# Two attention layers with a capacity-bound and a routed expert FFN

A Trainium2 kernel in raw Bass, and a series of changes to it. Each change is traced through the code, then its result is given.

One Python list, `plan`, orders the work over the 8 batches and two layers, and each engine walks it and issues only the items that belong to it. PE writes eight PSUM banks, ACT and DVE copy results out, Pool masks, normalises and issues the indirect DMAs, and SP moves rows and weights. `lay` records for every bank use which use came before it, `released` gives the semaphore count that frees that use, and `filled` gives the count that marks a bank as full. The first layer's expert FFNs run as one item after step `FFN_AFTER`. The second layer's experts run as the `moe` item after step `MOE_AFTER`: Pool has by then scattered the tokens into `xs` in the `scat` items, SP loads them in groups of `GRP` tiles, PE, ACT and DVE process 39 tiles, and Pool scatters the answers into `yt`, from which SP fills `Y`.

## The inputs

The reference program's inputs, by name, type and shape:

~~~text
L0_attn_x: float32 [8, 256, 128]
L0_attn_Wq: float32 [128, 128]
L0_attn_bq: float32 [128]
L0_attn_Wk: float32 [128, 128]
L0_attn_bk: float32 [128]
L0_attn_Wv: float32 [128, 128]
L0_attn_bv: float32 [128]
L0_attn_Wo: float32 [128, 128]
L0_attn_bo: float32 [128]
L0_ffn_Wr: float32 [128, 8]
L0_ffn_W1: float32 [8, 128, 512]
L0_ffn_b1: float32 [8, 512]
L0_ffn_W2: float32 [8, 512, 128]
L0_ffn_b2: float32 [8, 128]
L1_attn_Wq: float32 [128, 128]
L1_attn_bq: float32 [128]
L1_attn_Wk: float32 [128, 32]
L1_attn_bk: float32 [32]
L1_attn_Wv: float32 [128, 32]
L1_attn_bv: float32 [32]
L1_attn_Wo: float32 [128, 128]
L1_attn_bo: float32 [128]
L1_ffn_ln_scale: float32 [128]
L1_ffn_ln_bias: float32 [128]
L1_ffn_router_w: float32 [8, 128]
L1_ffn_router_b: float32 [8]
L1_ffn_up_w: float32 [8, 512, 128]
L1_ffn_up_b: float32 [8, 512]
L1_ffn_down_w: float32 [8, 128, 512]
L1_ffn_down_b: float32 [8, 128]
~~~

## The kernel

This version passes the check below. Parts that the changes do not touch are left out, as marked.

~~~python
from contextlib import ExitStack
import numpy as np
import concourse.bass as bass
from concourse import mybir
F32 = mybir.dt.float32
F32R = mybir.dt.float32r
BF16 = mybir.dt.bfloat16
U32 = mybir.dt.uint32
ALU = mybir.AluOpType
ACT = mybir.ActivationFunctionType
AX = mybir.AxisListType
P = 128
NB, T, C = 8, 256, 128
NT = NB * T // P
TPB = T // P
NH, HD = 16, 8
NKV = 4
E0, H0 = 8, 512
CAP = int(T / E0 * 1.25)
NSLOT = E0 * CAP
GCH = [(0, 3), (3, 3), (6, 2)]
E1, H1 = 8, 512
HC = H0 // P
EPS = 1e-5
I32 = mybir.dt.int32
NTILE = (NT * P * 2 - E1) // P + E1
NROW = NTILE * P
GRP = 4
NGRP = (NTILE + GRP - 1) // GRP
SCALE = float(HD) ** -0.5
NEG = -1e30
NSTK = 3
NV = 3
WARM = [(), ()]
QK_ROWS, ST_ROWS = 96, 104
KS = 4
CO_ID, CO_MASK, CO_TRI, CO_ONE = 0, P, 2 * P, 3 * P
CO_C, CO_S = 4 * P, 4 * P + T
CO_I8 = 4 * P + 2 * T
CO_IN = CO_I8 + E0
CO_SEL = CO_IN + CAP
CO_THR = CO_SEL + 4
CO_PRE = CO_THR + NT
CO_J = CO_PRE + E1 * E1
CO_STEP = CO_J + NTILE
CO_BQ = CO_STEP + E1
CO_B1 = CO_BQ + 6
CO_B2 = CO_B1 + E0 * HC
CO_RW = CO_B2 + E0
CO_LN = CO_RW + E1
CO_TOK = CO_LN + 2
CO_DUMP = CO_TOK + NT
CO_UB = CO_DUMP + NTILE
NCONST = CO_UB + 2 * (KS + 16) + KS + 4 + 4 + HC
def constants(w):
    t = np.zeros((P, NCONST), np.float32)
    r, c = np.arange(P)[:, None], np.arange(P)[None, :]
    t[:, CO_ID:CO_ID + P] = r == c
    t[:, CO_MASK:CO_MASK + P] = np.where(c > r, NEG, 0.0)
    t[:, CO_TRI:CO_TRI + P] = r < c
    t[:, CO_ONE:CO_ONE + P] = 1.0
    inv = (np.float32(1.0) / np.float32(10000.0) ** (np.arange(0, HD, 2, dtype=np.float32) / np.float32(HD))).astype(np.float32)
# ... lines 63 to 77 left out
    t[:, CO_STEP:CO_STEP + E1] = np.append(np.diff(home), 0)
    t[:, CO_BQ], t[:, CO_BQ + 1] = w["L0_attn_bq"], w["L0_attn_bk"]
    for a in range(2):
        t[:, CO_BQ + 2 + a] = halves(w["L1_attn_bq"], a)
        t[0:NKV * HD, CO_BQ + 4 + a] = halves(w["L1_attn_bk"], a)
    t[:, CO_B1:CO_B1 + E0 * HC] = w["L0_ffn_b1"].reshape(E0 * HC, P).T
    t[:, CO_B2:CO_B2 + E0] = w["L0_ffn_b2"].T
    t[:, CO_RW:CO_RW + E1] = w["L1_ffn_router_w"].T
    t[:, CO_LN], t[:, CO_LN + 1] = w["L1_ffn_ln_scale"], w["L1_ffn_ln_bias"]
    t[:, CO_TOK:CO_TOK + NT] = 1 + 2 * (P * np.arange(NT)[None, :] + np.arange(P)[:, None])
    t[:, CO_DUMP:CO_UB] = 1 + 2 * NT * P + P * np.arange(NTILE)[None, :] + np.arange(P)[:, None]
    for e in range(E1):
        t[:, CO_UB + home[e]:CO_UB + home[e] + HC] = w["L1_ffn_up_b"][e].reshape(HC, P).T
    return t
def halves(x, a):
    x = x.reshape(x.shape[:-1] + (-1, 1, HD // 2, 2))[..., a]
    return np.concatenate([x, x], axis=-2).reshape(x.shape[:-3] + (-1,))
def layer_weights(w):
    q1, k1 = w["L1_attn_Wq"], w["L1_attn_Wk"]
    return [np.concatenate([w["L0_attn_Wq"], w["L0_attn_Wk"], w["L0_attn_Wv"], w["L0_attn_Wo"], w["L0_ffn_Wr"]], axis=1),
            np.concatenate([halves(q1, 0), halves(q1, 1), halves(k1, 0), halves(k1, 1), w["L1_attn_Wv"], w["L1_attn_Wo"]],
                           axis=1)]
def expert_home(e):
    return (e // 3) * (KS + 16) + KS + 4 + 4 * (e % 3)
def down_biases(w):
    t = np.zeros((1, NSTK * (KS + 16), C // 4), np.float32)
    for e in range(E1):
        t[0, expert_home(e):expert_home(e) + 4] = w["L1_ffn_down_b"][e].reshape(4, C // 4)
    return t.reshape(1, -1)
PE_MASK = 10
FFN_AFTER, MOE_AFTER = 2, 14
YC_AT = (43, 45, 47, 49, 53, 56, 60, 64)
def attention_plan():
    plan = []
    for t in range(2 * NB + 3):
        a, b, c, d = (divmod(x, NB) if 0 <= x < 2 * NB else None for x in (t, t - 1, t - 2, t - 3))
        g, e = (x if 0 <= x < NB else None for x in (t - 3, t - 4))
        def add(kind, batch, *rest):
            if batch is not None:
                plan.append((kind, *batch, *rest))
        def ffn0(kind, batch, *rest):
            if batch is not None:
                plan.append((kind, 0, batch, *rest))
        def layer1(kind, batch):
            if batch is not None:
                plan.append((kind, 1, batch))
        for u in range(12):
# ... lines 125 to 165 left out
            if t == NB + 4 and u == 3:
                plan.append(("rank",))
            if t == NB + 4 and u == 4:
                plan.append(("slots",))
            if t == NB + 4 and u == 7:
                plan.append(("homes",))
            if t == NB + 4 and u == 10:
                plan.append(("gate1",))
            at = 12 * (t - NB - 4) + u
            if 5 <= at < 35:
                plan.append(("scat", at - 5))
            if at in (33, 34):
                plan.append(("scat", at - 3))
            if at in YC_AT:
                plan.append(("yc", YC_AT.index(at)))
            if u == 4:
                layer1("py", e)
                ffn0("disp", g)
                ffn0("gm", g)
            if u == 5:
                add("ott", d)
                layer1("po", e)
# ... lines 188 to 195 left out
                add("pv", c, 0)
                ffn0("gt", g, 0)
                ffn0("gte", g, 0)
            if u == 9:
                add("pv", c, 1)
                layer1("px", e)
                ffn0("gt", g, 1)
                ffn0("gte", g, 1)
            if u == 10:
                add("ocp", c, 0)
                layer1("pl", e)
            if u == 11:
                add("pv", c, 2)
        if t == FFN_AFTER:
            plan.append(("ffn",))
        if t == MOE_AFTER:
            plan.append(("moe",))
    return plan
def nat_unit(v):
    return (0, range(2 * v, 2 * v + 2)) if v < 2 else (1, range(v - 2, v - 1))
UP_BANKS, TURN_BANKS, DOWN_BANKS = ("N0", "N1", "S0"), ("M0", "S1"), ("P0", "M1")
FFN_BANKS = "N0 N1 S0 S1 M0 M1".split()
MOE_BANKS = UP_BANKS + TURN_BANKS + DOWN_BANKS
def bank_uses(item):
    kind = item[0]
    if kind == "xt":
        return [("N0 N1 S0 S1".split()[item[1] % 4], item)]
    if kind == "lg":
        return [("P0", item)]
    if kind == "cum":
# ... lines 226 to 259 left out
INPUTS = [
# ... lines 261 to 265 left out
DIRECT = ["L0_attn_x", "L0_attn_bv", "L0_attn_bo", "L0_ffn_W1", "L0_ffn_W2", "L1_attn_bv", "L1_attn_bo",
          "L1_ffn_router_b"]
def build(nc, w, table, wp_d, moe_d, b2_d, out):
    ctx = ExitStack()
    with ctx:
        def sb(name, shape, dt=F32):
            return ctx.enter_context(nc.sbuf_tensor(name, shape, dt))
        def sem(name):
            return ctx.enter_context(nc.semaphore(name))
        def dram(name, shape):
            return nc.dram_tensor(name, shape, F32, kind="Internal").ap()
        X = sb("X", [P, NT, C])
        XI = sb("XI", [P, NT, C + 1])
        XN = XI[:, :, 0:C]
        XT = sb("XT", [P, NT * P])
        K = sb("consts", [P, NCONST])
# ... lines 282 to 284 left out
        WP = [sb(f"WP{L}", [P, x.shape[1]]) for L, x in enumerate(wp_d)]
# ... lines 286 to 290 left out
        WkAB = WP[1][:, 2 * C:2 * C + 64].rearrange("c (j n) -> c j n", j=2)
        bcol = K[:, CO_BQ:CO_BQ + 6]
        bvb = [sb(f"bvb{L}", [P, C]) for L in range(2)]
        bob = [sb(f"bob{L}", [P, C]) for L in range(2)]
        b1T, b2T = K[:, CO_B1:CO_B1 + E0 * HC], K[:, CO_B2:CO_B2 + E0]
        upb = K[:, CO_UB:NCONST]
        ucol = [sb(f"ucol{i}", [P, HC]) for i in range(2)]
        B2 = sb("B2", [P, NSTK * (KS + 16), C // 4])
        EI = sb("EI", [P, 3, GRP], U32)
        aside, early = sb("aside", [P, GRP]), sb("early", [P, 1])
        rw, lns, lnb = K[:, CO_RW:CO_RW + E1], K[:, CO_LN:CO_LN + 1], K[:, CO_LN + 1:CO_LN + 2]
        rwS, rwB = sb("rwS", [P, E1]), sb("rwB", [P, E1])
        rbb = sb("rbb", [P, E1])
        rc = sb("rc", [P, 2, E1])
        stats = sb("stats", [P, NT, 6])
        mv = sb("mv", [P, NT, 2])
        vpe = sb("vpe", [P, NT])
        rstd = sb("rstd", [P, NT])
        mhalf = sb("mhalf", [P, NT])
        stats2, mv2 = sb("stats2", [P, NT, 6]), sb("mv2", [P, NT, 2])
        rstd2 = sb("rstd2", [P, NT])
        XQ = sb("XQ", [P, 4, T], F32R)
        ROT = [sb(f"ROT{i}", [P, 4, T]) for i in range(2)]
        with ExitStack() as under:
            STK = [under.enter_context(nc.sbuf_tensor(f"STK{i}", [P, KS + 16, T], F32R)) for i in range(NSTK)]
        EW = sb("EW", [P, NSTK * (KS + 16), T])
        NM = [sb(f"NM{i}", [P, 2, TPB, NH // 2]) for i in range(2)]
        MS = [sb(f"MS{i}", [NH // 2, 2, T], F32R) for i in range(2)]
        PT = sb("PT", [P, 4, 3, 512])
        VA = [sb(f"VA{i}", [P, TPB, NH, 32]) for i in range(NV)]
        OT = sb("OT", [P, 4 * T])
        rcp = sb("rcp", [P, TPB, NH])
        ON = sb("ON", [P, TPB, C])
        ONT = sb("ONT", [P, T])
# ... lines 325 to 338 left out
        LATE = sb("LATE", [P, 8448])
        def late(at, n):
            return LATE[:, at:at + n]
        ys = late(0, 3 * P).rearrange("p (k c) -> p k c", k=3)
        F_H = [late(1280 * i, HC * NSLOT) for i in range(2)]
        GT = [late(2560 + 768 * i, 768).rearrange("p (k t) -> p k t", k=3) for i in range(2)]
        xd = late(4096, NB * NSLOT).rearrange("p (b e n) -> p b e n", b=NB, e=E0)
        DM = late(6656, TPB * NSLOT).rearrange("p (q e n) -> p q e n", q=TPB, e=E0)
        GM = late(7296, TPB * NSLOT).rearrange("p (q e n) -> p q e n", q=TPB, e=E0)
        F_W = [ROT[i][:, :, :].rearrange("p a t -> p (a t)") for i in range(2)]
# ... lines 349 to 354 left out
        Y = late(0, NT * 2 * C).rearrange("p (i k c) -> p i k c", k=2, c=C)
        E_W1 = [late(2048 + 512 * i, 512) for i in range(2)]
        E_W2 = [late(3072 + 512 * i, 512) for i in range(2)]
        E_X = [late(4096 + GRP * (C + 1) * i, GRP * (C + 1)).rearrange("p (j c) -> p j c", c=C + 1) for i in range(2)]
        E_H = [late(5128 + 512 * i, 512) for i in range(2)]
        E_Y = [late(6152 + C * i, C) for i in range(4)]
        E_XT = [late(6664 + P * i, P) for i in range(2)]
        names = "N0 N1 S0 S1 P0 P1 M0 M1".split()
        bank = {n: ctx.enter_context(nc.psum_tensor(f"ps_{n}", [P, 512], F32)) for n in names}
        scr = [[dram(f"scr{L}_{b}", (2, P, 3, T)) for b in range(NB)] for L in range(2)]
        xs, yt = dram("xs", (NROW, C + 1)), dram("yt", (1 + 2 * NT * P + NROW, C))
        scm = [[[dram(f"scm{L}_{b}_{h}", (NH // 2, 2, T)) for h in range(2)] for b in range(NB)] for L in range(2)]
        full = {n: sem(f"full_{n}") for n in names}
        x0_in, x_in, k_in, w_in, wo_in, f_in = (sem(n) for n in ("x0_in", "x_in", "k_in", "w_in", "wo_in", "f_in"))
        const_ok, id_in, mv0_ok, rstd0_ok = sem("const_ok"), sem("id_in"), sem("mv0_ok"), sem("rstd0_ok")
        va_ok, zero_ok, ones_ok = sem("va_ok"), sem("zero_ok"), sem("ones_ok")
        mv_ok, rstd_ok, xn_ok, xt_ok = sem("mv_ok"), sem("rstd_ok"), sem("xn_ok"), sem("xt_ok")
        xbo_ok = sem("xbo_ok")
        dstep = sem("dstep")
        pstep = sem("pstep")
# ... lines 375 to 407 left out
        def seq(L, b):
            return L * NB + b
        def released(use):
# ... lines 411 to 418 left out
                return cum_ok, 1
            if kind in ("lg", "cum", "rcon"):
                return {"lg": (lg_ok, 1), "cum": (key_ok, 1), "rcon": (rc_ok, 1)}[kind]
            L, b, n = use[1], use[2], seq(use[1], use[2])
            if kind == "nat":
                return nm_ok, 12 * n + use[3] + 1
            if kind == "st":
                return exp_ok, 12 * n + 3 * use[3] + use[4] + 1
            if kind == "o":
                return ocp_ok, 2 * n + use[3] + 1
            if kind == "otr":
                return on_ok, 2 * n + use[3] + 1
            if kind == "qk":
                return (qlo_ok, n + 1) if L == 0 else (rot_ok, b + 1)
            if kind == "mxt":
                return mlo_ok, 2 * n + use[3] + 1
            if kind == "gt":
                return gt_ok, 2 * b + use[3] + 1
            if kind in ("py", "po", "px", "pl"):
                return {"py": ys_ok, "po": x2_ok, "px": xt_ok, "pl": lg1_ok}[kind], b + 1
            return {"ott": (ont_ok, n + 1), "proj": (x1_ok, n + 1), "val": (val_ok, n + 1), "dsm": (xd_ok, b + 1)}[kind]
# ... lines 440 to 443 left out
        def lay(plan):
            for item in plan:
                for n, use in bank_uses(item):
                    if (n, use) in filled:
                        continue
                    before[n, use] = last_use.get(n)
                    last_use[n] = use
                    if use[0] in ("moe", "ffn"):
                        continue
                    if use[0] == "o":
                        filled[n, use] = pv_ok, 4 * seq(use[1], use[2]) + 2 * use[3] + 2
                    else:
                        count[n] += 1
                        filled[n, use] = full[n], count[n]
        lay(prologue + plan)
        def await_free(eng, n, use):
            if before[n, use] is not None:
                eng.wait_ge(*released(before[n, use]))
        def await_full(eng, n, use):
            eng.wait_ge(*filled[n, use])
        x_d = w["L0_attn_x"].rearrange("b (q p) c -> p (b q) c", p=P)
        out_d = out.rearrange("b (q p) c -> p (b q) c", p=P)
# ... lines 466 to 471 left out
        def _(sp):
# ... lines 473 to 475 left out
            def stack(L, b):
# ... lines 477 to 485 left out
                if n >= NSTK:
                    await_full(sp, "S1", ("st", *back(L, b, NSTK), 3, 2))
                else:
                    sp.wait_ge(zero_ok, n + 1)
# ... lines 490 to 512 left out
            def attention(plan):
                for item in plan:
                    if item[0] == "stack":
                        stack(*item[1:])
                    if item[0] == "mrow":
                        mrow(*item[1:])
            def ffn():
                with sp.Fori(2, E0 - 1, 2) as e0:
                    for i in range(2):
                        sp.wait_ge(y_full, e0 + (i - 1))
                        sp.dma_start(F_W[i][:, 0:H0], w["L0_ffn_W1"][bass.ds(e0 + i, 1)].rearrange("a p n -> (a p) n"))\
                          .then_inc(fw_in[i], 16)
                        sp.dma_start(F_W[i][:, H0:].rearrange("p (m c) -> p m c", m=HC),
                                     w["L0_ffn_W2"][bass.ds(e0 + i, 1)].rearrange("a (m p) c -> p (a m) c", p=P))\
                          .then_inc(fw_in[i], 16)
            def load_group(g):
                n = min(GRP, NTILE - GRP * g)
                if g >= 2:
                    sp.wait_ge(et_full, GRP * (g - 1))
                sp.dma_start(E_X[g % 2][:, 0:n, :],
                             xs[P * GRP * g:P * (GRP * g + n)].rearrange("(j p) c -> p j c", p=P)).then_inc(xs_in[g % 2], 16)
            def answers(tc):
                sp.dma_start(Y[:, 4 * tc:4 * tc + 4].rearrange("p i k c -> p i (k c)"),
                             yt[1:1 + 2 * NT * P].rearrange("(i p k) c -> p i (k c)", p=P, k=2)[:, 4 * tc:4 * tc + 4])\
                  .then_inc(back_in[tc], 16)
            def moe():
                sp.wait_ge(scat_w, 16 * 2 * NT)
                for g in range(NGRP):
                    load_group(g)
                for i in range(4):
                    sp.wait_ge(yt_w[i], 16 * ((NTILE - i + 3) // 4))
                for tc in range(4):
                    answers(tc)
            first = plan.index(("stack", 0, 0)) + 1
            attention(plan[:first])
            for e in range(2):
                sp.dma_start(F_W[e][:, 0:H0], w["L0_ffn_W1"][e]).then_inc(fw_in[e], 16)
                sp.dma_start(F_W[e][:, H0:].rearrange("p (m c) -> p m c", m=HC),
                             w["L0_ffn_W2"][e].rearrange("(m p) c -> p m c", p=P)).then_inc(fw_in[e], 16)
            at, to = plan.index(("ffn",)), plan.index(("moe",))
            attention(plan[first:at])
            ffn()
            sp.wait_ge(va_ok, NV)
            sp.dma_start(xs.rearrange("(j p) c -> p j c", p=P), zero[:, None, :].broadcast_to((P, NTILE, C + 1))).then_inc(xs_zero, 16)
            attention(plan[at:to])
            moe()
            attention(plan[to:])
            for tc in range(4):
                sp.wait_ge(yc_ok, 2 * tc + 2)
                sp.wait_ge(x1_ok, NB + 2 * tc + 2)
                sp.dma_start(out_d[:, 4 * tc:4 * tc + 4, :], X[:, 4 * tc:4 * tc + 4, :]).then_inc(out_sem, 16)
            sp.wait_ge(out_sem, 64)
        @block.gpsimd
        def _(pool):
            pool.memset(mhalf[:], -0.5).then_inc(pstep, 1)
            def zeros(i):
                pool.memset(STK[i][0:QK_ROWS, KS:, :].bitcast(F32), 0.0).then_inc(zero_ok, 1)
            def rsqrt(tiles, done):
                pool.tensor_scalar(vpe[:, tiles], mv[:, tiles, 1], EPS, 1.0, ALU.add, ALU.mult).then_inc(pstep, 1)
                pool.wait_ge(pstep, 2 if tiles.start == 0 else 3)
                pool.tensor_tensor(rstd[:, tiles], vpe[:, tiles], mhalf[:, tiles], ALU.pow).then_inc(done, 1)
# ... lines 574 to 590 left out
            def mask(L, b, g):
                n = 4 * seq(L, b) + g
                pool.wait_ge(exp_ok, 3 * (n + 1))
                diag = [PT[:, g, 0:2, :].rearrange("k r (i q) -> k (r i) q", i=2)[:, :, 0:P],
                        PT[:, g, 2, :].rearrange("k (i q) -> k i q", i=4)]
# ... lines 596 to 599 left out
            def gated(b):
# ... lines 601 to 604 left out
                pool.tensor_tensor(GM[:], DM[:], gate[:, 2 * b:2 * b + 2, :, None].broadcast_to((P, TPB, E0, CAP)),
                                   ALU.mult).then_inc(gm_ok, 1)
            def norm_a(b):
                s = slice(2 * b, 2 * b + 2)
                pool.wait_ge(mvb_ok, b + 1)
                pool.tensor_scalar(vpe[:, s], mv[:, s, 1], EPS, 1.0, ALU.add, ALU.mult).then_inc(vpea_ok, 1)
                pool.wait_ge(vpea_ok, b + 1)
                pool.tensor_tensor(rstd[:, s], vpe[:, s], mhalf[:, s], ALU.pow).then_inc(rstdb_ok, 1)
# ... lines 613 to 618 left out
            def norm_b(b):
                s = slice(2 * b, 2 * b + 2)
                pool.wait_ge(mvc_ok, b + 1)
                pool.tensor_scalar(vpe[:, s], mv2[:, s, 1], EPS, 1.0, ALU.add, ALU.mult).then_inc(vpeb_ok, 1)
                pool.wait_ge(vpeb_ok, b + 1)
                pool.tensor_tensor(rstd2[:, s], vpe[:, s], mhalf[:, s], ALU.pow).then_inc(rstdc_ok, 1)
            def rotate(b):
                n, i = b, b % 2
                pool.wait_ge(rot_ok, n + 1)
                for j, rows in ((0, P), (2, NKV * HD)):
                    last = pool.tensor_tensor(ROT[i][0:rows, j, :], ROT[i][0:rows, j, :], ROT[i][0:rows, j + 1, :],
                                              ALU.subtract)
                last.then_inc(rsub_ok, 1)
            def scatter(m):
                k, i = divmod(m, NT)
                if m == 0:
                    pool.wait_ge(slot_ok, 1)
                    pool.wait_ge(xs_zero, 16)
                    pool.wait_ge(xnb_ok, NT)
                if m == NT:
                    pool.wait_ge(scat_w, 16 * NT)
                    pool.tensor_scalar(XI[:, :, C], K[:, CO_TOK:CO_TOK + NT], 1.0, 1.0, ALU.add, ALU.mult).then_inc(tok_ok, 1)
                    pool.wait_ge(tok_ok, 1)
                pool.indirect_dma_start(xs, bass.IndirectOffsetOnAxis(ap=slot[:, i, k:k + 1], axis=0), XI[:, i, :], None)\
                    .then_inc(scat_w, 16)
            def moe():
                for j in range(NTILE):
                    pool.wait_ge(ei_ok, j // GRP + 1)
                    pool.wait_ge(ey_ok, j + 1)
                    pool.indirect_dma_start(yt, bass.IndirectOffsetOnAxis(ap=EI[:, j // GRP % 3, j % GRP:j % GRP + 1], axis=0),
                                            E_Y[j % 4], None).then_inc(yt_w[j % 4], 16)
# ... lines 650 to 667 left out
        def _(act):
# ... lines 669 to 688 left out
            def high(L, b):
# ... lines 690 to 692 left out
                if L == 0:
                    await_full(act, "M1", ("qk", L, b))
                    act.activation(XQ[:, 0, :], bank["M1"][:, 0:T], ACT.Identity, bias=bcol[:, 0:1])
                    act.activation(XQ[:, 2, :], bank["M1"][:, T:2 * T], ACT.Identity, bias=bcol[:, 1:2])\
# ... lines 697 to 701 left out
            def exps(L, b, g, r):
                n, u = 4 * seq(L, b) + g, 3 * g + r
                s = f"S{u % 2}"
                if r == 0 and n >= 4:
                    act.wait_ge(pv_ok, n - 3)
                await_full(act, s, ("st", L, b, g, r))
                act.activation(PT[:, g, r, :], bank[s][:], ACT.Exp, scale=SCALE).then_inc(exp_ok, 1)
            def max_high(L, b, h):
                n = 2 * seq(L, b) + h
                if n >= 2:
                    act.wait_ge(scm_w[h], 16 * seq(L, b))
                await_full(act, "M1", ("mxt", L, b, h))
                act.activation(MS[h][:, 0, :], bank["M1"][0:NH // 2, 0:T], ACT.Copy).then_inc(mhi_ok, 1)
            def copy_o(L, b, h):
                n = seq(L, b)
                if n >= 1 and h == 0:
                    await_full(act, "P1", ("otr", *back(L, b, 1), 1))
                p = f"P{h}"
                await_full(act, p, ("o", L, b, h))
                act.activation(OT[:, 512 * h:512 * (h + 1)], bank[p][:], ACT.Copy).then_inc(ocp_ok, 1)
            def copy_ont(L, b):
                n = seq(L, b)
                await_full(act, "P0", ("ott", L, b))
                if n >= 1:
                    await_full(act, "P1", ("proj", *back(L, b, 1)))
                act.activation(ONT[:], bank["P0"][:, 0:T], ACT.Copy).then_inc(ont_ok, 1)
            def copy_xd(b):
                await_full(act, "M0", ("dsm", 0, b))
                act.activation(xd[:, b, :, :].rearrange("c e n -> c (e n)"), bank["M0"][:, 0:NSLOT], ACT.Copy)\
                    .then_inc(xd_ok, 1)
            def copy_gt(b, k):
                if k == 0:
                    await_full(act, "M1", ("gt", 0, b, 0))
                    if b >= 2:
                        await_full(act, f"M{b % 2}", ("po", 1, b - 2))
# ... lines 737 to 756 left out
            def ffn():
                with act.Fori(0, E0 - 1, 2) as e0:
                    for i in range(2):
                        act.activation(ucol[i][:], b1T[:, bass.ds((e0 + i) * HC, HC)], ACT.Copy).then_inc(ucol_ok, 1)
                        act.wait_ge(ucol_ok, e0 + (i + 1))
                        for m in range(HC):
                            act.wait_ge(up_full, HC * (e0 + i) + (m + 1))
                            act.activation(F_H[i][:, NSLOT * m:NSLOT * (m + 1)],
                                           bank[f"{'NS'[m // 2]}{m % 2}"][:, 0:NSLOT], ACT.Relu,
                                           bias=ucol[i][:, m:m + 1]).then_inc(h_ok, 1)
            def expert_weights(e):
                at = expert_home(e)
                act.dma_start(EW[:, at:at + 4, :].rearrange("p a t -> p (a t)"), moe_d[e]).then_inc(ew_in, 16)
            def moe():
                act.activation(early[:], K[:, 0:1], ACT.Gelu)
                for j in range(NTILE):
                    act.wait_ge(eu_in, j + 1)
                    if j >= 2:
                        act.wait_ge(ey_full, j - 1)
                    act.wait_ge(eu_full, j + 1)
                    for m in range(HC):
                        act.activation(E_H[j % 2][:, P * m:P * (m + 1)], bank[UP_BANKS[j % 3]][:, P * m:P * (m + 1)],
                                       ACT.Gelu, bias=ucol[j % 2][:, m:m + 1]).then_inc(eh_ok, 1)
                act.wait_ge(eh_ok, HC * NTILE)
                act.sem_inc(moe_ok, 1)
            def attention(plan):
                for item in plan:
                    k = item[0]
                    if k == "hi":
                        high(*item[1:])
                        if item[1:] == (0, 0):
                            ones_rows(0)
                    if k == "xt":
                        copy_xt0(item[1])
                    if k == "lg":
                        ones_rows(1)
                        ones_rows(2)
                    if k == "exp":
                        exps(*item[1:])
                    if k == "mrow":
                        max_high(*item[1:])
                    if k == "ocp":
                        copy_o(*item[1:])
                    if k == "oev":
                        copy_ont(*item[1:])
                    if k == "dse":
                        copy_xd(item[2])
                    if k == "gte":
                        copy_gt(*item[2:])
                    if k == "py":
                        copy_ys(item[2])
                    if k == "px":
                        copy_xt(item[2])
                    if k == "route":
                        route()
                    if k == "r1d":
                        route1()
                    if k == "ffn":
                        ffn()
                    if k == "ew":
                        expert_weights(item[1])
                    if k == "moe":
                        moe()
            attention(plan)
        @block.vector
        def _(dve):
            chain = [0]
            def link(ins):
                chain[0] += 1
                ins.then_inc(dstep, 1)
                dve.wait_ge(dstep, chain[0])
# ... lines 828 to 832 left out
            for i in range(NV):
                dve.memset(VA[i][:, :, :, HD:HD + 1], 1.0).then_inc(va_ok, 1)
            def moments(tiles, done):
                for i in tiles:
# ... lines 837 to 845 left out
            def first_norm():
                dve.wait_ge(x0_in, 16)
                moments(range(4), mv0_ok)
                dve.wait_ge(mv0_ok, 1)
                dve.wait_ge(rstd0_ok, 1)
                standardise(range(4))
                dve.wait_ge(x_in, 16)
                moments(range(4, NT), mv_ok)
                dve.wait_ge(mv_ok, 1)
                dve.wait_ge(k_in, 16)
                dve.wait_ge(id_in, 16)
                dve.tensor_copy(XI[:, :, C], K[:, CO_TOK:CO_TOK + NT])
                for dst, at in ((identb, CO_ID), (maskb, CO_MASK), (trib, CO_TRI), (oneb, CO_ONE)):
                    last = dve.tensor_copy(dst[:], K[:, at:at + P])
                last.then_inc(const_ok, 1)
                low(0, 0)
                dve.wait_ge(rstd_ok, 1)
                standardise(range(4, NT))
            def top2():
                link(dve.tensor_copy(tif[:], tix[:, :, 0:2]))
                for k in range(2):
# ... lines 867 to 869 left out
            def route():
                await_full(dve, "P0", ("lg",))
                dve.tensor_copy(lg[:].rearrange("p a e -> p (a e)"), bank["P0"][:, 0:NT * E0]).then_inc(lg_ok, 1)
                dve.wait_ge(lg_ok, 1)
                for i in range(NT):
# ... lines 875 to 886 left out
                link(dve.reciprocal(rz[:], zs[:]))
                dve.tensor_tensor(gate[:], ex[:], rz[:, :, None].broadcast_to((P, NT, E0)), ALU.mult).then_inc(gate_ok, 1)
            def keys():
                await_full(dve, "P1", ("cum",))
                dve.scalar_tensor_tensor(out=key[:].rearrange("p a e -> p (a e)"), in0=bank["P1"][:, 0:NT * E0],
                                         scalar=1.0, in1=sel[:].rearrange("p a e -> p (a e)"),
                                         op0=ALU.add, op1=ALU.mult).then_inc(key_ok, 1)
                dve.wait_ge(key_ok, 1)
            def row_max(L, b, u):
                n = seq(L, b)
                if u == 0 and n >= 2:
                    await_full(dve, "M1", ("mxt", *back(L, b, 2), 1))
                h = u // 6
                qt, slots = nat_unit(u % 6)
# ... lines 901 to 932 left out
            def values(L, b):
# ... lines 934 to 936 left out
                if n == 0:
                    dve.wait_ge(va_ok, NV)
                    dve.wait_ge(wo_in, 16 * 2)
                if n >= NV:
                    dve.wait_ge(pv_ok, 4 * (n - NV + 1))
                dve.tensor_tensor(VA[n % NV][:, :, 0:nk, 0:HD],
                                  bank["M0"][:, 0:TPB * nk * HD].rearrange("k (t h d) -> k t h d", t=TPB, h=nk),
# ... lines 944 to 950 left out
            def normalise(L, b):
                n = seq(L, b)
                for q in range(TPB):
# ... lines 954 to 956 left out
                    if n >= 1 and q == 0:
                        await_full(dve, "P0", ("ott", *back(L, b, 1)))
                    dve.tensor_tensor(ON[:, q, :].rearrange("q (h d) -> q h d", h=NH), o[:, :, 0:HD],
                                      rcp[:, q, :, None].broadcast_to((P, NH, HD)), ALU.mult).then_inc(on_ok, 1)
            def residual(L, b):
                n = seq(L, b)
                await_full(dve, "P1", ("proj", L, b))
                if L == 0:
                    dve.wait_ge(xbo_ok, 1)
# ... lines 966 to 983 left out
            def router_constants():
                dve.wait_ge(f_in, 16 * 5)
                dve.tensor_scalar(rwS[:], rw, lns, None, ALU.mult).then_inc(rcin_ok, 1)
                dve.tensor_scalar(rwB[:], rw, lnb, None, ALU.mult).then_inc(rcin_ok, 1)
                await_full(dve, "M0", ("rcon",))
                dve.tensor_copy(rc[:, 0, :], bank["M0"][:, 0:E1])
# ... lines 990 to 1079 left out
            def moe():
                dve.wait_ge(home_ok, 1)
                dve.wait_ge(ew_in, 16 * E1)
                def weights(j, at):
                    if j >= 2:
                        dve.wait_ge(eu_full, j - 1)
                    dve.tensor_copy(E_W1[j % 2].rearrange("p (a t) -> p a t", a=2), EW[:, bass.ds(at, 2), :]).then_inc(ew1_ok, 1)
                    if j >= 2:
                        dve.wait_ge(eh_ok, HC * (j - 1))
                    dve.tensor_copy(ucol[j % 2][:], upb[:, bass.ds(at, HC)]).then_inc(eu_in, 1)
                    dve.wait_ge(et_full, j + 1)
                    dve.tensor_copy(E_XT[j % 2], bank[TURN_BANKS[j % 2]][:, 0:P]).then_inc(et_ok, 1)
                    if j >= 2:
                        dve.wait_ge(ey_full, j - 1)
                    dve.tensor_copy(E_W2[j % 2].rearrange("p (a t) -> p a t", a=2), EW[:, bass.ds(at + 2, 2), :]).then_inc(ew2_ok, 1)
                def places(g):
                    dve.wait_ge(xs_in[g % 2], 16 * (g // 2 + 1))
                    n = min(GRP, NTILE - GRP * g)
                    link(dve.scalar_tensor_tensor(out=aside[:, 0:n], in0=E_X[g % 2][:, 0:n, C], scalar=0.0,
                                                  in1=K[:, CO_DUMP + GRP * g:CO_DUMP + GRP * g + n], op0=ALU.is_equal, op1=ALU.mult))
                    dve.tensor_tensor(EI[:, g % 3, 0:n], aside[:, 0:n], E_X[g % 2][:, 0:n, C], ALU.add).then_inc(ei_ok, 1)
                def evict(j, at):
                    dve.wait_ge(ey_full, j + 1)
                    if j >= 4:
                        dve.wait_ge(yt_w[j % 4], 16 * (j // 4))
                    dve.tensor_tensor(E_Y[j % 4].rearrange("p (a c) -> p a c", a=4),
                                      bank[DOWN_BANKS[j % 2]][:, 0:C].rearrange("p (a c) -> p a c", a=4),
                                      B2[:, bass.ds(at, 4), :], ALU.add).then_inc(ey_ok, 1)
                ats = []
                for j in range(NTILE):
                    ats.append(dve.value_load(home[0:1, j:j + 1], min_val=expert_home(0), max_val=expert_home(E1 - 1)))
                    if j % GRP == 0:
                        places(j // GRP)
                    weights(j, ats[j])
                    if j >= 2:
                        evict(j - 2, ats[j - 2])
                for j in range(NTILE - 2, NTILE):
                    evict(j, ats[j])
                dve.wait_ge(ey_ok, NTILE)
                dve.sem_inc(moe_ok, 1)
            def add_experts(b):
                dve.wait_ge(back_in[b // 2], 16)
                dve.wait_ge(x1_ok, sum(1 for x in plan[:plan.index(("yc", b))] if x[0] == "res"))
                if b > 0:
                    dve.wait_ge(yc_ok, b)
# ... lines 1125 to 1131 left out
            def ffn():
                dve.sem_inc(y_ok, 2)
                with dve.Fori(0, E0 - 1, 2) as e0:
                    for i in range(2):
                        dve.wait_ge(y_full, e0 + (i + 1))
                        dve.tensor_scalar(xd[:, :, bass.ds(e0 + i, 1), :].rearrange("c b e n -> c b (e n)"),
                                          bank[f"M{i}"][:, 0:NSLOT].rearrange("c (b n) -> c b n", b=NB),
                                          b2T[:, bass.ds(e0 + i, 1)], None, ALU.add).then_inc(y_ok, 1)
            def attention(plan):
                for at, item in enumerate(plan):
                    k = item[0]
                    if k == "max":
                        row_max(*item[1:])
                    if k == "lo" and item[1:] != (0, 0):
                        low(*item[1:])
                    if k == "qk" and item[1] == 1:
                        rotary(item[2])
                    if k == "vev":
                        values(*item[1:])
                    if k == "mrow":
                        max_low(*item[1:])
                    if k == "norm":
                        normalise(*item[1:])
                    if k == "res":
                        residual(*item[1:])
                    if k == "disp":
                        dispatch(item[2], at > plan.index(item))
                    if k == "rcon":
                        router_constants()
                    if k == "route":
                        route()
                    if k == "r1c":
                        route1c()
                    if k == "r1d":
                        route1d()
                    if k == "slots":
                        slots()
                    if k == "homes":
                        homes()
                    if k == "gate1":
                        gates()
                    if k == "moe":
                        moe()
                    if k == "yc":
                        add_experts(item[1])
                    if k == "ffn":
                        ffn()
                    if k == "keys":
                        keys()
                    if k == "po":
                        combine(item[2])
                    if k == "px":
                        normalise_x(item[2])
                    if k == "pl":
                        logits(item[2])
# ... lines 1187 to 1189 left out
        def _(pe):
# ... lines 1191 to 1202 left out
            def router():
                pe.wait_ge(xt0_ok, 4)
                for i in range(NT):
                    last = mm(bank["P0"][:, E0 * i:E0 * (i + 1)], XT[:, P * i:P * (i + 1)], Wr, start=True, stop=True)
                last.then_inc(full["P0"], 1)
            def cum():
                await_free(pe, "P1", ("cum",))
                pe.wait_ge(const_ok, 1)
                pe.wait_ge(sel_ok, 1)
                o = bank["P1"][:, 0:NT * E0]
                mm(o, trib[:], selb[:, 0:NT, :].rearrange("p a e -> p (a e)"), start=True, stop=False)
                mm(o.rearrange("p (b q e) -> p b q e", q=2, e=E0)[:, :, 1, :], oneb[:],
                   selb[:, 0:NT, :].rearrange("p (b q) e -> p b q e", q=2)[:, :, 0, :], start=False, stop=True)\
                    .then_inc(full["P1"], 1)
            def qk(L, b):
                x = XT[:, T * b:T * (b + 1)]
                if L == 0:
                    await_free(pe, "M1", ("qk", L, b))
                    for j in range(2):
                        last = mm(M1[:, T * j:T * (j + 1)], Wqk0[:, j, :], x, start=True, stop=True)
# ... lines 1223 to 1401 left out
            def moe():
                for n in MOE_BANKS:
                    await_free(pe, n, ("moe",))
                def turn(j):
                    if j % GRP == 0:
                        pe.wait_ge(xs_in[j // GRP % 2], 16 * (j // GRP // 2 + 1))
                    if j >= 2:
                        pe.wait_ge(et_ok, j - 1)
                    pe.transpose(bank[TURN_BANKS[j % 2]][:, 0:P], E_X[j // GRP % 2][:, j % GRP, 0:C], ident).then_inc(et_full, 1)
                def up(j):
                    o = bank[UP_BANKS[j % 3]]
                    pe.wait_ge(ew1_ok, j + 1)
                    pe.wait_ge(et_ok, j + 1)
                    if j >= 3:
                        pe.wait_ge(eh_ok, HC * (j - 2))
                    for m in range(HC):
                        last = mm(o[:, P * m:P * (m + 1)], E_W1[j % 2][:, P * m:P * (m + 1)], E_XT[j % 2], start=True, stop=True)
                    last.then_inc(eu_full, 1)
                def down(j):
                    pe.wait_ge(ew2_ok, j + 1)
                    if j >= 2:
                        pe.wait_ge(ey_ok, j - 1)
                    for m in range(HC):
                        pe.wait_ge(eh_ok, HC * j + m + 1)
                        last = mm(bank[DOWN_BANKS[j % 2]][:, 0:C], E_H[j % 2][:, P * m:P * (m + 1)],
                                  E_W2[j % 2][:, P * m:P * (m + 1)], start=(m == 0), stop=(m == HC - 1))
                    last.then_inc(ey_full, 1)
                turn(0)
                turn(1)
                up(0)
                for j in range(NTILE):
                    if j + 2 < NTILE:
                        turn(j + 2)
                    if j + 1 < NTILE:
                        up(j + 1)
                    down(j)
# ... lines 1438 to 1458 left out
            def attention(plan):
                for item in plan:
                    k = item[0]
                    if k in work:
                        work[k](*item[1:])
                    if k == "dsm":
                        dsm(item[2])
                    if k == "gt":
                        gt(*item[2:])
                    if k == "rcon":
                        rcon()
                    if k == "rank":
                        rank()
                    if k == "moe":
                        moe()
                    if k == "ffn":
                        ffn()
                    if k in layer1:
                        layer1[k](item[2])
                    if k == "xt":
                        xt0(item[1])
                    if k == "lg":
                        router()
                    if k == "cum":
                        cum()
            attention(plan)
def kernel(**inputs):
# ... lines 1486 to 1490 left out
    for name in DIRECT:
        a = np.ascontiguousarray(full[name])
        arrays[f"in_{name}"] = a
        aps[name] = nc.dram_tensor(f"in_{name}", a.shape, mybir.dt.from_np(a.dtype), kind="ExternalInput").ap()
# ... lines 1495 to 1500 left out
    table, moe_d, b2_d, *wp_d = (nc.dram_tensor(n, arrays[n].shape, F32, kind="ExternalInput").ap()
                           for n in ("in_table", "in_moe", "in_b2", "in_w0", "in_w1"))
    out = nc.dram_tensor("out_0", (NB, T, C), F32, kind="ExternalOutput").ap()
# ... lines 1504 to 1507 left out
~~~

## The check

Each version is built for the chip and then run in the instruction-level simulator with its race detector on. The run must end, and the outputs must be finite and agree with the reference within bounds. A version can fail by a data race (a PSUM bank conflict among them), a semaphore race, a deadlock, NaN or inf, wrong values, a read of memory that it has not written, or a refusal by the build. The simulator fills memory that was never written with NaN and refuses most reads of bytes that still belong to an earlier tile.

## Change 1, to the kernel above

~~~diff
--- before.py
+++ after.py
@@ -552,7 +552,7 @@
             at, to = plan.index(("ffn",)), plan.index(("moe",))
             attention(plan[first:at])
             ffn()
-            sp.wait_ge(va_ok, NV)
+            sp.wait_ge(const_ok, 1)
             sp.dma_start(xs.rearrange("(j p) c -> p j c", p=P), zero[:, None, :].broadcast_to((P, NTILE, C + 1))).then_inc(xs_zero, 16)
             attention(plan[at:to])
             moe()
~~~

The change makes SP wait for `const_ok` at 1, instead of `va_ok` at `NV`, before the DMA that fills `xs` from `zero`. Two things are to be checked: whether `const_ok` reaching 1 implies that every write of `zero` has completed, and whether the increment of `const_ok` in `first_norm` depends on nothing that SP issues after this wait.

The `NV` = 3 printed increments of `va_ok` come from DVE's loop `dve.memset(VA[i][:, :, :, HD:HD + 1], 1.0)`. `first_norm` is defined below that loop, so its `last.then_inc(const_ok, 1)` stands behind the memsets in DVE's queue, which the Trainium skill's page "PSUM — Partial Sum Buffer" describes as strict FIFO. `const_ok` at 1 therefore implies `va_ok` at 3. Any write of `zero` that the old wait placed ahead of the DMA is placed ahead of it by the new one.

SP reaches the wait after `ffn()`, whose last wait is `y_full` at 6 (`e0` = 6, `i` = 1). PE issues its `ffn` item after step t = 2, and the first `pv` for c = (0, 0) stands in that step. That `pv` reads `VA[0]`, which DVE's `values(0, 0)` fills from batch 0's normalised tiles. Those tiles come from `standardise(range(4))` inside `first_norm`, and DVE runs `first_norm` before its `attention(plan)`, so `values(0, 0)` is behind all of `first_norm`. `const_ok` is already 1 when SP arrives, and nothing SP issues later is needed.

Verdict: it passes the check.

Result: the version passed the check.

## Change 2, to the kernel above

~~~diff
--- before.py
+++ after.py
@@ -425,9 +425,9 @@
             if kind == "st":
                 return exp_ok, 12 * n + 3 * use[3] + use[4] + 1
             if kind == "o":
-                return ocp_ok, 2 * n + use[3] + 1
+                return ocp_ok, n + 1
             if kind == "otr":
-                return on_ok, 2 * n + use[3] + 1
+                return on_ok, n + 1
             if kind == "qk":
                 return (qlo_ok, n + 1) if L == 0 else (rot_ok, b + 1)
             if kind == "mxt":
@@ -451,7 +451,7 @@
                     if use[0] in ("moe", "ffn"):
                         continue
                     if use[0] == "o":
-                        filled[n, use] = pv_ok, 4 * seq(use[1], use[2]) + 2 * use[3] + 2
+                        filled[n, use] = pv_ok, 4 * seq(use[1], use[2]) + 4
                     else:
                         count[n] += 1
                         filled[n, use] = full[n], count[n]
@@ -631,6 +631,7 @@
                 last.then_inc(rsub_ok, 1)
             def scatter(m):
                 k, i = divmod(m, NT)
+                pool.wait_ge(exp_ok, sum(1 for x in plan[:plan.index(("scat", m))] if x[0] == "exp") - 2)
                 if m == 0:
                     pool.wait_ge(slot_ok, 1)
                     pool.wait_ge(xs_zero, 16)
~~~

The change alters the semaphore counts that release the `o` and `otr` uses and mark `o` as filled, and adds an `exp_ok` wait to `scatter`. Two things are to be checked: whether the four `pv` steps that `copy_o` awaits can finish without ACT work queued behind it, and whether `ocp_ok` and `on_ok` at `n + 1` imply that the named bank has been read.

`copy_o(0, 0, 0)` stands at u = 10 of step t = 2, where c is (0, 0), and now waits for `pv_ok` at 4 * 0 + 4 = 4. The plan puts `pv` 1 and 2 at u = 9 and 11, with `pv` 0 ahead of them. `exps` waits for `pv_ok` at `n - 3`, so groups count in ascending order and the fourth follows u = 11. Step 2 ends with `plan.append(("ffn",))`, so PE meets `ffn` before the fourth `pv`. `FFN_BANKS` holds S1, whose use `("st", 0, 0, 3, 2)` is released at `exp_ok` 3 * 3 + 2 + 1 = 12.

ACT stands at `copy_o` with `pv_ok` at 3. Behind it in ACT's in-order queue are the `exps` that brings `exp_ok` to 12 and the ReLU passes of ACT's `ffn()`, both of which PE needs. PE waits for ACT and ACT waits for PE.

At the second place, `ocp_ok` at `n + 1` = 1 counts only half 0, so it does not imply that P1 has been read; `on_ok` has the same shortfall. Those uses follow the fourth `pv`, so the deadlock comes first.

Verdict: it deadlocks.

Result: the version deadlocked.

~~~text
DeadlockException: Deadlock detected!
simulate(): machine quiescent with 12 timeline(s) still parked — deadlock:
  Core 0: ACT waits for PE, PE waits for ACT.
  The program has branches, so an instruction said to be still to come may never run.
  Core 0: ACT is stuck at I-1220 (Activation, kernel.py:722): pv_ok (Sem159) is 3 and must be >= 4. PE I-6001 (Matmult, kernel.py:1307) would add 1, but comes 54 instructions after I-5896, where PE is stuck; 60 more instructions would add to it.
  Core 0: PE is stuck at I-5896 (EventSemaphore, just after kernel.py:1307): exp_ok (Sem157) is 11 and must be >= 12. ACT I-1222 (Activation, kernel.py:709) would add 1, but comes 1 instruction after I-1220, where ACT is stuck; 180 more instructions would add to it.
[cut]
~~~

## Change 3, on top of change 1

~~~diff
--- before.py
+++ after.py
@@ -50,7 +50,7 @@
 CO_LN = CO_RW + E1
 CO_TOK = CO_LN + 2
 CO_DUMP = CO_TOK + NT
-CO_UB = CO_DUMP + NTILE
+CO_UB = CO_DUMP + 1
 NCONST = CO_UB + 2 * (KS + 16) + KS + 4 + 4 + HC
 def constants(w):
     t = np.zeros((P, NCONST), np.float32)
@@ -84,8 +84,8 @@
     t[:, CO_B2:CO_B2 + E0] = w["L0_ffn_b2"].T
     t[:, CO_RW:CO_RW + E1] = w["L1_ffn_router_w"].T
     t[:, CO_LN], t[:, CO_LN + 1] = w["L1_ffn_ln_scale"], w["L1_ffn_ln_bias"]
-    t[:, CO_TOK:CO_TOK + NT] = 1 + 2 * (P * np.arange(NT)[None, :] + np.arange(P)[:, None])
-    t[:, CO_DUMP:CO_UB] = 1 + 2 * NT * P + P * np.arange(NTILE)[None, :] + np.arange(P)[:, None]
+    t[:, CO_TOK:CO_TOK + NT] = 2 * (P * np.arange(NT)[None, :] + np.arange(P)[:, None])
+    t[:, CO_DUMP] = 2 * NT * P + np.arange(P)
     for e in range(E1):
         t[:, CO_UB + home[e]:CO_UB + home[e] + HC] = w["L1_ffn_up_b"][e].reshape(HC, P).T
     return t
@@ -297,7 +297,7 @@
         ucol = [sb(f"ucol{i}", [P, HC]) for i in range(2)]
         B2 = sb("B2", [P, NSTK * (KS + 16), C // 4])
         EI = sb("EI", [P, 3, GRP], U32)
-        aside, early = sb("aside", [P, GRP]), sb("early", [P, 1])
+        early = sb("early", [P, 1])
         rw, lns, lnb = K[:, CO_RW:CO_RW + E1], K[:, CO_LN:CO_LN + 1], K[:, CO_LN + 1:CO_LN + 2]
         rwS, rwB = sb("rwS", [P, E1]), sb("rwB", [P, E1])
         rbb = sb("rbb", [P, E1])
@@ -362,7 +362,7 @@
         names = "N0 N1 S0 S1 P0 P1 M0 M1".split()
         bank = {n: ctx.enter_context(nc.psum_tensor(f"ps_{n}", [P, 512], F32)) for n in names}
         scr = [[dram(f"scr{L}_{b}", (2, P, 3, T)) for b in range(NB)] for L in range(2)]
-        xs, yt = dram("xs", (NROW, C + 1)), dram("yt", (1 + 2 * NT * P + NROW, C))
+        xs, yt = dram("xs", (NROW, C + 1)), dram("yt", (2 * NT * P + P, C))
         scm = [[[dram(f"scm{L}_{b}_{h}", (NH // 2, 2, T)) for h in range(2)] for b in range(NB)] for L in range(2)]
         full = {n: sem(f"full_{n}") for n in names}
         x0_in, x_in, k_in, w_in, wo_in, f_in = (sem(n) for n in ("x0_in", "x_in", "k_in", "w_in", "wo_in", "f_in"))
@@ -533,7 +533,7 @@
                              xs[P * GRP * g:P * (GRP * g + n)].rearrange("(j p) c -> p j c", p=P)).then_inc(xs_in[g % 2], 16)
             def answers(tc):
                 sp.dma_start(Y[:, 4 * tc:4 * tc + 4].rearrange("p i k c -> p i (k c)"),
-                             yt[1:1 + 2 * NT * P].rearrange("(i p k) c -> p i (k c)", p=P, k=2)[:, 4 * tc:4 * tc + 4])\
+                             yt[0:2 * NT * P].rearrange("(i p k) c -> p i (k c)", p=P, k=2)[:, 4 * tc:4 * tc + 4])\
                   .then_inc(back_in[tc], 16)
             def moe():
                 sp.wait_ge(scat_w, 16 * 2 * NT)
@@ -854,6 +854,7 @@
                 dve.wait_ge(mv_ok, 1)
                 dve.wait_ge(k_in, 16)
                 dve.wait_ge(id_in, 16)
+                dve.tensor_copy(zero[:, C:C + 1], K[:, CO_DUMP:CO_DUMP + 1])
                 dve.tensor_copy(XI[:, :, C], K[:, CO_TOK:CO_TOK + NT])
                 for dst, at in ((identb, CO_ID), (maskb, CO_MASK), (trib, CO_TRI), (oneb, CO_ONE)):
                     last = dve.tensor_copy(dst[:], K[:, at:at + P])
@@ -1095,9 +1096,7 @@
                 def places(g):
                     dve.wait_ge(xs_in[g % 2], 16 * (g // 2 + 1))
                     n = min(GRP, NTILE - GRP * g)
-                    link(dve.scalar_tensor_tensor(out=aside[:, 0:n], in0=E_X[g % 2][:, 0:n, C], scalar=0.0,
-                                                  in1=K[:, CO_DUMP + GRP * g:CO_DUMP + GRP * g + n], op0=ALU.is_equal, op1=ALU.mult))
-                    dve.tensor_tensor(EI[:, g % 3, 0:n], aside[:, 0:n], E_X[g % 2][:, 0:n, C], ALU.add).then_inc(ei_ok, 1)
+                    dve.tensor_copy(EI[:, g % 3, 0:n], E_X[g % 2][:, 0:n, C]).then_inc(ei_ok, 1)
                 def evict(j, at):
                     dve.wait_ge(ey_full, j + 1)
                     if j >= 4:
~~~

The change numbers the rows of `yt` from zero, stores a per-partition dump row in `zero[:, C]`, and has `places` copy indices straight into `EI`. Two things are to be checked: whether `yt` writes from different tiles to one dump row are ordered or permitted to overlap, and whether column `C` of `zero` holds its final value before SP's DMA into `xs` reads it.

SP copies row p of `zero` into rows `(j p)` of `xs` for all 39 tiles, so every row starts with index 4096 + p. `scatter` replaces 4096 of the 4992 rows; 896 keep that index, whatever their tile. Pool's `moe` waits only for `ei_ok` and for `ey_ok` at `j + 1`. The one wait that orders a write of `yt` after an earlier one is in `evict`, `yt_w[j % 4]` at `16 * (j // 4)`, which orders tile j after tile j - 4 but after none of the three between.

The Trainium skill's page "DMA: Bandwidth & Descriptors" says that a shared queue or engine does not order two writes; the completion semaphore does. Two tiles fewer than four apart that are both padded at partition p, such as the part-filled tiles of two experts or an empty tile beside a part-filled one, write the same row 4096 + p unordered, which is a data race on `yt`. `answers` reads only `yt[0:2 * NT * P]`, so on a chip no answer would be harmed.

The copy into `zero[:, C:C + 1]` precedes `last.then_inc(const_ok, 1)` on DVE, and SP waits for `const_ok` before its DMA, so the second place holds.

Verdict: it fails with a data race.

Result: the version failed with a data race.

~~~text
RaceCondition: Single-core race (core 0)
WRITE(yt) without proper synchronization with prior op WRITE(yt) that updates yt_w1 to 16, but this WRITE only waited on yt_w1 >= 0. Both are SDMA packets (numbered per (queue, engine) ring, over the whole run, in the order their producers registered them): prior is packet #38 on SWDGE queue 0 (qPoolDynamic) engine 8; current is packet #40 on SWDGE queue 0 (qPoolDynamic) engine 8: same ring (engine 8), but no packet from #38 up to (not including) #40 carries DMB or WB, and a bit on the later packet itself orders nothing before it. Remedy: DMB or WB on the earlier packet (or one between them) i [cut]
[cut]
~~~

## Change 4, to the kernel above

~~~diff
--- before.py
+++ after.py
@@ -172,10 +172,8 @@
             if t == NB + 4 and u == 10:
                 plan.append(("gate1",))
             at = 12 * (t - NB - 4) + u
-            if 5 <= at < 35:
-                plan.append(("scat", at - 5))
-            if at in (33, 34):
-                plan.append(("scat", at - 3))
+            if 5 <= at < 47 and (at - 5) % 4 < 3:
+                plan.append(("scat", 3 * ((at - 5) // 4) + (at - 5) % 4))
             if at in YC_AT:
                 plan.append(("yc", YC_AT.index(at)))
             if u == 4:
@@ -631,6 +629,7 @@
                 last.then_inc(rsub_ok, 1)
             def scatter(m):
                 k, i = divmod(m, NT)
+                pool.wait_ge(exp_ok, sum(1 for x in plan[:plan.index(("scat", m))] if x[0] == "exp") - 2)
                 if m == 0:
                     pool.wait_ge(slot_ok, 1)
                     pool.wait_ge(xs_zero, 16)
~~~

The change spreads the `scat` items over more plan positions, three in every four, and makes `scatter` wait on an `exp_ok` count taken from the plan. Two things are to be checked: whether all 32 `scat` items precede `moe` in Pool's queue, so that `scat_w` can reach SP's count, and whether each awaited `exp_ok` count is reachable without Pool work queued behind that wait.

`at` is 12 * (t - 12) + u, and `moe` is appended after t = `MOE_AFTER` = 14, whose last position is 12 * 2 + 11 = 35. There `at - 5` is 30, which gives m = 3 * 7 + 2 = 23. The next item, m = 24, needs `at - 5` = 32, which is position 37 in step 15. Pool therefore has 24 `scat` items ahead of `moe` and eight behind it.

SP's `moe` begins with `sp.wait_ge(scat_w, 16 * 2 * NT)`, a count of 512, while 24 scatters give 24 * 16 = 384. Pool, in its own `moe`, waits for `ei_ok` at 1 before the first tile. That increment is in DVE's `places(0)`, which waits for `xs_in[0]` at 16. The DMA that raises `xs_in[0]` is `load_group(0)`, which SP issues only after the `scat_w` wait. SP waits for Pool, Pool for DVE and DVE for SP.

The `exp_ok` wait takes no part in this circle. It closes even when every awaited `exp_ok` count has been reached, so the second place cannot open it.

Verdict: it deadlocks.

Result: the version deadlocked.

~~~text
DeadlockException: Deadlock detected!
simulate(): machine quiescent with 11 timeline(s) still parked — deadlock:
  Core 0: DVE waits for SP, SP waits for PL, PL waits for DVE.
  The program has branches, so an instruction said to be still to come may never run.
  Core 0: DVE is stuck at I-3615 (TensorScalarPtr, kernel.py:1097): xs_in0 (Sem195) is 0 and must be >= 16. SP I-450 (DMACopy, kernel.py:530) would add 16, but SP is stuck at it; 4 more instructions would add to it.
  Core 0: SP is stuck at I-450 (DMACopy, kernel.py:530): scat_w (Sem192) is 384 and must be >= 512. PL I-1116 (DMACopy, kernel.py:641) would add 16, but comes 120 instructions after I-916, where PL is stuck; 7 more instructions would add to it.
[cut]
~~~

## Change 5, to the kernel above

~~~diff
--- before.py
+++ after.py
@@ -533,7 +533,7 @@
                              xs[P * GRP * g:P * (GRP * g + n)].rearrange("(j p) c -> p j c", p=P)).then_inc(xs_in[g % 2], 16)
             def answers(tc):
                 sp.dma_start(Y[:, 4 * tc:4 * tc + 4].rearrange("p i k c -> p i (k c)"),
-                             yt[1:1 + 2 * NT * P].rearrange("(i p k) c -> p i (k c)", p=P, k=2)[:, 4 * tc:4 * tc + 4])\
+                             yt[0:2 * NT * P].rearrange("(i p k) c -> p i (k c)", p=P, k=2)[:, 4 * tc:4 * tc + 4])\
                   .then_inc(back_in[tc], 16)
             def moe():
                 sp.wait_ge(scat_w, 16 * 2 * NT)
~~~

The change makes `answers` read `yt` from row 0 instead of row 1, keeping the number of rows. Two things are to be checked: whether the row indices that `CO_TOK` supplies to `EI` match the rows from which `answers` fills each position of `Y`, and whether every row of `yt` in the new slice is written before it is read.

For token q = 128 * i + p, `CO_TOK` holds 1 + 2q, and `scatter` adds 1 for the second choice. `places` adds `aside`, which is zero wherever the index is not zero, so choice k of token q goes to row 1 + 2q + k of `yt`. `answers` splits its slice as `"(i p k) c -> p i (k c)"`, so `Y` at (p, i, k) takes slice row 2q + k. With the slice starting at row 0, that is `yt` row 2q + k, one row below the one written for it: k = 1 receives the token's first answer, and k = 0 receives the preceding token's second, except for token 0, which has none.

The token indices cover rows 1 to 4096. A padded row has index 0 and takes its `CO_DUMP` value, which starts at 1 + 2 * 16 * 128 = 4097. Row 0 is therefore written by no tile. The DMA of `answers(0)` reads it for p = 0, i = 0, k = 0, and the check fills unwritten memory with NaN, so the 128 values of that row are NaN. This is met at the first read, before the shifted answers could be compared with the reference.

Verdict: it produces NaN or inf.

Result: the version produced NaN or inf.

~~~text
NonfiniteError: yt has 128 nan elements, 0.09765625%
~~~

## Change 6, to the kernel above

~~~diff
--- before.py
+++ after.py
@@ -202,7 +202,6 @@
                 ffn0("gt", g, 1)
                 ffn0("gte", g, 1)
             if u == 10:
-                add("ocp", c, 0)
                 layer1("pl", e)
             if u == 11:
                 add("pv", c, 2)
@@ -213,7 +212,7 @@
     return plan
 def nat_unit(v):
     return (0, range(2 * v, 2 * v + 2)) if v < 2 else (1, range(v - 2, v - 1))
-UP_BANKS, TURN_BANKS, DOWN_BANKS = ("N0", "N1", "S0"), ("M0", "S1"), ("P0", "M1")
+UP_BANKS, TURN_BANKS, DOWN_BANKS = ("N0", "N1", "S0"), ("M0", "S1"), ("P1", "M1")
 FFN_BANKS = "N0 N1 S0 S1 M0 M1".split()
 MOE_BANKS = UP_BANKS + TURN_BANKS + DOWN_BANKS
 def bank_uses(item):
~~~

The change drops the `ocp` item for half 0 at u = 10 of the plan's steps and replaces `P0` with `P1` in `DOWN_BANKS`. Two things are to be checked: whether `copy_o` still runs for both halves, so that `OT` is complete and `ocp_ok` reaches its awaited counts, and whether `P1` holds no unfinished `pv` accumulation when `moe` writes it.

`copy_o` adds 1 to `ocp_ok` per call, and `released` frees `("o", L, b, h)` at `2 * n + use[3] + 1`, which assumes two calls per batch. The removed line issued the call for half 0, so one call per batch remains. After `copy_o(0, 0, 1)`, `ocp_ok` is 1 and the first half of `OT` is unwritten.

For batch (0, 0), P1's next use is `otr`, which `copy_o` names on that bank; PE may write it when `ocp_ok` is 2. `normalise` takes all `NH` heads of one query tile from each `otr`, so every `otr` needs both halves of `OT`, and PE stops at `otr` of (0, 0). The second increment is `copy_o(0, 1, 1)`, which waits for `pv_ok` at 4 * 1 + 2 + 2 = 8. In step 3, `pv` 1 and 2 for (0, 1) are at u = 9 and 11, while `ott` for (0, 0), which follows `otr`, is at u = 5, so PE has those `pv` steps behind the blocked one. DVE's `normalise(0, 0)` waits for `otr`, and ACT's `exps` of batch (0, 1) wait for S banks that PE no longer fills.

At the second place, `pv` 2 of (1, 4) leaves P1 half accumulated just before `moe`. Its release needs `ocp_ok` 26, after a `pv` behind `moe`. Step 3 stops first.

Verdict: it deadlocks.

Result: the version deadlocked.

~~~text
DeadlockException: Deadlock detected!
simulate(): machine quiescent with 19 timeline(s) still parked — deadlock:
  core 0 I-1274: parked on SemWait { wait: SyncWait { sync_type: semaphore, id: 102, ant_name: Some("full_S0"), wait_mode: sem_ge_imm, wait_value: Some(10), wait_reg: None }, receive_overhead_ns: 8 }
  core 0 I-1276: parked on DeviceAcquire { device: Engine { engine: Activation, component: WAIT_STAGE }, role: OTHER, parts: DeviceParts { mask: 65535, mode: 0 } }
  core 0 I-1278: parked on DeviceAcquire { device: Engine { engine: Activation, component: WAIT_STAGE }, role: OTHER, parts: DeviceParts { mask: 65535, mode: 0 } }
  core 0 I-170: parked on SemWait { wait: SyncWait { sync_type: semaphore, id: 148, ant_name: Some("mlo_ok"), wait_mode: sem_ge_imm, wait_value: Some(5), wait_reg: None }, receive_overhead_ns: 0 }
[cut]
~~~
